# Start-up rework of a graph-convolution kernel: longer raw-gather prologue, earlier source indices, contiguous row loads and weights loaded in pieces

A Trainium2 kernel in raw Bass, reviewed for correctness before it was run.

## The reference

~~~python
import numpy as np
import jax
import jax.numpy as jnp
def _softmax(x, axis=-1):
    return jax.nn.softmax(x, axis=axis)
def _gelu(x):
    return jax.nn.gelu(x, approximate=True)
def _silu(x):
    return jax.nn.silu(x)
def _sigmoid(x):
    return jax.nn.sigmoid(x)
def _layernorm(x, axis=-1, eps=1e-05):
    m = jnp.mean(x, axis=axis, keepdims=True)
    v = jnp.var(x, axis=axis, keepdims=True)
    return (x - m) / jnp.sqrt(v + eps)
def _scatter_add(tgt, idx, src, axis=0):
    return tgt.at[idx].add(src)
def _segment_sum(src, seg, n):
    return jax.ops.segment_sum(src, seg, n)
kernel_name = 'mk_gnn_resnorm_d1_gnn_r8_0c96a6'
def setup_inputs(seed: int=0):
    np.random.seed(seed)
    _w = jnp.asarray
    def _rec_inputs():
        import jax
        import jax.numpy as jnp
        _gk = jax.random.key(seed)
        x = -0.0006008 + 1.001 * jax.random.normal(jax.random.fold_in(_gk, 1), (6250, 128), jnp.float32)
        src = jax.random.randint(jax.random.fold_in(_gk, 2), (200000,), 0, 6250, jnp.int32)
        dst = jax.random.randint(jax.random.fold_in(_gk, 3), (200000,), 0, 6250, jnp.int32)
        _o = jnp.argsort(dst, stable=True)
        src = src[_o]
        dst = dst[_o]
        edge_type_65 = jax.random.randint(jax.random.fold_in(_gk, 12), (200000,), 0, 65, jnp.int32)
        return (x, src, dst, edge_type_65)
    x, src, dst, edge_type_65 = _rec_inputs()
    def _L0_gnn_setup():
        import jax, jax.numpy as jnp
        import numpy as np
        EPS = 1e-05
        key = jax.random.key(seed)
        ks = jax.random.split(key, 10)
        N, E, F_IN, F_OUT, R = (2500, 80000, 128, 128, 65)
        x = jax.random.normal(ks[0], (N, F_IN), dtype=jnp.float32)
        edge_index = jax.random.randint(ks[1], (2, E), 0, N, dtype=jnp.int64)
        edge_type = jax.random.randint(ks[2], (E,), 0, R, dtype=jnp.int64)
        s = 1.0 / np.sqrt(F_IN)
        W_rel = jax.random.normal(ks[3], (R, F_IN, F_OUT), dtype=jnp.float32) * s
        W_root = jax.random.normal(ks[4], (F_IN, F_OUT), dtype=jnp.float32) * s
        bias = jax.random.normal(ks[5], (F_OUT,), dtype=jnp.float32) * s
        W_res = jax.random.normal(ks[6], (F_IN, F_OUT), dtype=jnp.float32) * s
        b_res = jax.random.normal(ks[7], (F_OUT,), dtype=jnp.float32) * s
        gamma = jnp.ones((F_OUT,), dtype=jnp.float32)
        beta = jnp.zeros((F_OUT,), dtype=jnp.float32)
        return {'x': x, 'edge_index': edge_index, 'edge_type': edge_type, 'W_rel': W_rel, 'W_root': W_root, 'bias': bias, 'W_res': W_res, 'b_res': b_res, 'gamma': gamma, 'beta': beta}
    _L0_gnn_all = _L0_gnn_setup()
    _L0_gnn_in = {k: v for k, v in _L0_gnn_all.items() if k in ('W_rel', 'W_root', 'bias', 'W_res', 'b_res', 'gamma', 'beta')}
    del _L0_gnn_all
    return {'x': x, 'src': src, 'dst': dst, 'edge_type_65': edge_type_65, 'L0_gnn_W_rel': _L0_gnn_in['W_rel'], 'L0_gnn_W_root': _L0_gnn_in['W_root'], 'L0_gnn_bias': _L0_gnn_in['bias'], 'L0_gnn_W_res': _L0_gnn_in['W_res'], 'L0_gnn_b_res': _L0_gnn_in['b_res'], 'L0_gnn_gamma': _L0_gnn_in['gamma'], 'L0_gnn_beta': _L0_gnn_in['beta']}
def reference(x, src, dst, edge_type_65, L0_gnn_W_rel, L0_gnn_W_root, L0_gnn_bias, L0_gnn_W_res, L0_gnn_b_res, L0_gnn_gamma, L0_gnn_beta):
    import jax
    import jax.numpy as jnp
    def _L0_gnn_ref(x, edge_index, edge_type, W_rel, W_root, bias, W_res, b_res, gamma, beta):
        import jax, jax.numpy as jnp
        import numpy as np
        EPS = 1e-05
        N, F_in = x.shape
        R = W_rel.shape[0]
        src, dst = (edge_index[0], edge_index[1])
        seg = dst * R + edge_type
        msrc = x[src]
        sums = jax.ops.segment_sum(msrc, seg, num_segments=N * R).reshape(N, R, F_in)
        cnt = jax.ops.segment_sum(jnp.ones_like(seg, dtype=x.dtype), seg, num_segments=N * R).reshape(N, R, 1)
        agg = sums / jnp.maximum(cnt, 1.0)
        conv = jnp.einsum('nri,rio->no', agg, W_rel) + x @ W_root + bias
        h = conv + x @ W_res + b_res
        mean = h.mean(axis=0)
        var = jnp.mean(jnp.square(h - mean), axis=0)
        h = (h - mean) * jax.lax.rsqrt(var + EPS) * gamma + beta
        return jax.nn.relu(h)
    edge_index = jnp.stack([src, dst])
    x = _layernorm(x + _L0_gnn_ref(x, edge_index, edge_type_65, L0_gnn_W_rel, L0_gnn_W_root, L0_gnn_bias, L0_gnn_W_res, L0_gnn_b_res, L0_gnn_gamma, L0_gnn_beta), axis=-1)
    return x
_drawn_inputs = setup_inputs
def setup_inputs(seed=0):
    import zlib
    import numpy as np
    out = dict(_drawn_inputs(seed))
    spreads = {'L0_gnn_gamma': (1.0, 0.2), 'L0_gnn_beta': (0.0, 0.1)}
    factors = {}
    for name, (base, spread) in spreads.items():
        noise = np.random.default_rng([zlib.crc32(name.encode()), seed]).standard_normal(out[name].shape)
        drawn = base * np.exp(spread * noise) if base else spread * noise
        out[name] = jnp.asarray(drawn.astype(out[name].dtype))
    for name, factor in factors.items():
        out[name] = (out[name] * factor).astype(out[name].dtype)
    return out
~~~

## The kernel before

This version passed the check below.

Parts that the change does not touch are left out, as marked.

~~~python
from contextlib import ExitStack
import concourse.bass as bass
from concourse import mybir
import numpy as np
F32 = mybir.dt.float32
F32R = mybir.dt.float32r
BF16 = mybir.dt.bfloat16
F16 = mybir.dt.float16
I32 = mybir.dt.int32
ALU = mybir.AluOpType
ACT = mybir.ActivationFunctionType
AX = mybir.AxisListType
ENG = mybir.EngineType
P = 128
GC = 16
TC = 128
SLOTS = 6
WIN = 72
HALO = 64
SB = 16
RING = 18
NOH = 10
NPS = 6
SP_FIRST = 110
SP_EVERY = 72
SP_LOAD = 182
NSX = 2
XS_AHEAD = 6
HI_AHEAD = 12
LO_AHEAD = 4
UP = 6
CMAX = 12
PE_CMP = 70
DVE_READ = 36
DVE_SEG = 40
DVE_CMP = 76
DVE_SUM = 94
DVE_W = 96
WARM = 20
DROWS = 3
PE_ROWS = 108
DVE_COLS = 114
PE_OFFS = 116
DVE_OFFS = 122
SCALE = 27720.0
EPS = 1e-5
NODES = "the sources are numbers of nodes"
CLAMPED = "the offsets are clamped to the aggregation region when they are made"
def ceil_div(a, b):
    return -(-a // b)
def gnn(nc, x, src, dst, et, w_rel, w_root, bias, w_res, b_res, gamma, beta, out):
    N, F = x.shape
    E = src.shape[0]
    R = w_rel.shape[0]
    assert F == P and w_rel.shape[1] == P and w_rel.shape[2] == P
    NCH = ceil_div(E, P)
    ELAST = E - (NCH - 1) * P
    G = ceil_div(NCH, GC)
    NPAIR = G // 2
    NTL = ceil_div(NCH, TC)
    NR = NCH - (NTL - 1) * TC
    GT = TC // GC
    GLAST = ceil_div(NR, GC)
    assert G % 2 == 0 and NTL >= 2 and NPAIR >= 3 and 0 < ELAST < P
    W6 = SLOTS * R
    OW = (SLOTS + 1) * R + 1
    GN = WIN + SLOTS
    PREG = 2 * GN * R
    XT = N // P
    NREM = N - XT * P
    assert XT % 4 == 0 and 0 < NREM
    XPIECE = XT // 4
    NROOT = XT // 4 + 1
    IW = OW // 3
    assert OW == 3 * IW
    HB = 2 * IW
    NBLK = ceil_div(N, HB)
    HW = 2 * HALO + P
    EW = HALO + P
    GK = 2048
    NGK = E // GK
    GREM = E - NGK * GK
    assert ELAST == HALO and HALO % SB == 0
    NT = ceil_div(N, P)
    NLAST = N - (NT - 1) * P
    BG = 7
    assert BG - DROWS == 4
    NB = NT // BG
    assert NB * BG == NT and NB > 3
    BNC = 250
    assert N % BNC == 0
    EARLY = N // BNC - 1
    LAST_G = 2 * (NPAIR - 1)
    xtab = nc.dram_tensor("xtab", (N, 2 * F), F32, kind="Internal").ap()
    hinit = nc.dram_tensor("hinit", (P, N), F32, kind="Internal").ap()
    def last_of_group(c):
        return c % GC == GC - 1 or c == NCH - 1
    by_sp = list(range(SP_FIRST, NCH - 1, SP_EVERY))
    assert all(c % TC for c in by_sp) and SP_FIRST >= RING
    by_pool = [c for c in range(NCH) if c not in by_sp]
    turn_of = {c: n for n, c in enumerate(by_pool)} | {c: n for n, c in enumerate(by_sp)}
    def pair_len(p):
        return min(2 * GC, NCH - p * 2 * GC)
    def row_loads(t):
        return 6 + 3 * t if t < NTL - 1 else 6 + 3 * (NTL - 2) + 7
    with ExitStack() as ctx:
        def sb(name, shape, dt):
            return ctx.enter_context(nc.sbuf_tensor(name, shape, dt))
        def pb(name, shape, dt):
            return ctx.enter_context(nc.psum_tensor(name, shape, dt))
        def sem(name):
            return ctx.enter_context(nc.semaphore(name))
        wsb = sb("wsb", [P, R * F], F32)
        agg = sb("agg", [P, 2 * PREG], F32)
        H = sb("H", [P, N + WIN], F32)
# ... lines 116 to 143 left out
        NFL = 2 * NTL + NTL * GT
# ... lines 145 to 163 left out
        NS = 3
# ... lines 165 to 169 left out
        XST = (XT + 1) * 2 * F
# ... lines 171 to 173 left out
        assert XS0 >= 512 and XN0 >= PREG and XN1 + 512 <= 2 * PREG
        pieces = agg[:, XS0:XN0].rearrange("p (t f) -> p t f", f=2 * F)
        stage = agg[:, XS0:XN0].bitcast(F32R).rearrange("p (t f) -> p t f", f=2 * F)
        xnat = agg[:, XN0:XN1].rearrange("p (t f) -> p t f", f=F)
        rest = agg[:, XN1:2 * PREG]
        head = agg[:, 0:XS0]
        WLO = R - RING
        first_x = wsb[:, WLO * F:R * F].rearrange("p (c f) -> p c f", f=F)
        xTs = [xT, rest[:, 0:512], head[:, 0:512]]
        xin = agg[:, PREG:PREG + NT * P].rearrange("p (t f) -> p t f", f=F)
        oo = [agg[:, PREG + (NT + s * BG) * P:PREG + (NT + (s + 1) * BG) * P].rearrange("p (t f) -> p t f", f=F)
              for s in range(2)]
        assert (NT + 2 * BG) * P <= PREG
# ... lines 187 to 205 left out
        NCMP = 2 * HALO // SB
        NXT = len(xTs)
        assert 2 * NXT == NPS and UP <= NROOT and UP * 4 <= 2 * XPIECE and XPIECE == 4 * NXT and NCMP == 8
        assert UP == NPS and 4 * (NROOT - UP) + 3 <= 2 * GC
        CNT_PAIR = PE_CMP // (2 * GC)
        TURN_PAIR = PE_ROWS // (2 * GC)
# ... lines 212 to 215 left out
        assert PE_CMP + 2 * NCMP <= DVE_SUM and DVE_OFFS // (2 * GC) == TURN_PAIR and PE_ROWS % (2 * GC) > 10
        def pair_of_count(t):
            return (t - 1) * TC // (2 * GC) + CNT_PAIR
        def pair_of_turn(t):
            return (t - 1) * TC // (2 * GC) + TURN_PAIR
        rows_in = sem("rows_in")
        x_in = [sem(f"x_in{s}") for s in range(5)]
        w_in = sem("w_in")
        wroot_in = sem("wroot_in")
        small_in = sem("small_in")
        cleared = sem("cleared")
        consts = sem("consts")
        hi_rdy = sem("hi_rdy")
        lo_rdy = sem("lo_rdy")
# ... lines 230 to 242 left out
        turn_ps = sem("turn_ps")
        colsT_rdy = sem("colsT_rdy")
        offc_rdy = sem("offc_rdy")
        off_ps = sem("off_ps")
        offs_rdy = sem("offs_rdy")
        oh_rdy = sem("oh_rdy")
        gath = [sem(f"gath{s}") for s in range(RING)]
        sgath = [sem(f"sgath{s}") for s in range(NSX)]
        snum_in = [sem(f"snum_in{s}") for s in range(2)]
        xs_rdy = sem("xs_rdy")
        agg_ps = sem("agg_ps")
        evac = sem("evac")
        root_tr = sem("root_tr")
# ... lines 256 to 309 left out
        def rows_ps(b, t):
            return last_banks[2 * (b % NS) + t // 4][:, t % 4 * P:(t % 4 + 1) * P]
        def col(c, n=1):
            return cols[:, c:c + n]
        def tc(c):
            return tcol[:, c:c + 1]
        def colvec(a):
            return a.rearrange("(p a) -> p a", a=1)
        def registers(ap, engine, hi):
            return nc.values_load_multi_w_load_instructions(
                ap, engines=[engine], min_val=0, max_val=hi, skip_runtime_bounds_check_because=CLAMPED)[1]
# ... lines 321 to 331 left out
        GMM = ceil_div(R, 4)
# ... lines 333 to 337 left out
        @block.sync
        def _(sp):
            def load_rows(t):
                a, n = t * TC * P, TC * P
                def rows(vec, lo, hi):
                    return vec[lo:hi].rearrange("(c e) -> c e", e=P)
                def spans(vec, lo, m):
                    return bass.AP(tensor=vec.tensor, offset=vec.offset + lo, ap=[[P, m], [1, HW]])
                if t == 0:
                    sp.dma_start(dend[:], dst[E - 1:E].rearrange("(a e) -> a e", a=1).to_broadcast([P, 1])).then_inc(rows_in, 16)
                if t < NTL - 1:
                    sp.dma_start(srcr[:], rows(src, a, a + n)).then_inc(rows_in, 16)
                    for tile, vec in ((dsth, dst), (eth, et)):
                        if t == 0:
                            sp.dma_start(tile[0:1, HALO:HW], vec[0:HW - HALO].rearrange("(a e) -> a e", a=1)).then_inc(rows_in, 16)
                            sp.dma_start(tile[1:TC, :], spans(vec, P - HALO, TC - 1)).then_inc(rows_in, 16)
                        else:
                            sp.dma_start(tile[:], spans(vec, a - HALO, TC)).then_inc(rows_in, 16)
                    return
                m = NR - 1
                b = a + m * P
                sp.dma_start(srcr[0:m, :], rows(src, a, b)).then_inc(rows_in, 16)
                sp.dma_start(srcr[m:m + 1, 0:ELAST], src[b:E].rearrange("(a e) -> a e", a=1)).then_inc(rows_in, 16)
                for tile, vec in ((dsth, dst), (eth, et)):
                    sp.dma_start(tile[0:m, :], spans(vec, a - HALO, m)).then_inc(rows_in, 16)
                    sp.dma_start(tile[m:NR, 0:P], rows(vec, b - HALO, E)).then_inc(rows_in, 16)
                sp.dma_start(dsth[m:m + 1, P:HW], dpad[0:1, :]).then_inc(rows_in, 16)
            sp.wait_ge(cleared, 3)
            load_rows(0)
            sp.wait_ge(rows_in, 16 * row_loads(0))
            for q in range(4):
                lo, hi = q * XPIECE, (q + 1) * XPIECE
                sp.dma_start(xnat[:, lo:hi, :], x[0:XT * P, :].rearrange("(p t) f -> p t f", t=XT)[:, lo:hi, :]
                             ).then_inc(x_in[q], 16)
            sp.wait_ge(cleared, 4)
            sp.dma_start(xnat[0:NREM, XT, :], x[XT * P:N, :]).then_inc(x_in[4], 16)
            for q in range(5):
                sp.wait_ge(lo_rdy, q + 1)
                sp.wait_ge(hi_rdy, q + 1)
                if q < 4:
                    lo, hi = q * XPIECE, (q + 1) * XPIECE
                    sp.dma_start(xtab[0:XT * P, :].rearrange("(p t) f -> p t f", t=XT)[:, lo:hi, :],
                                 pieces[:, lo:hi, :]).then_inc(tab_out if q < 3 else tab_rest, 16)
                else:
                    sp.dma_start(xtab[XT * P:N, :], pieces[0:NREM, XT, :]).then_inc(tab_rest, 16)
            sp.dma_start(wsb[:, 0:WLO * F].rearrange("p (r f) -> p r f", f=F),
                         w_rel[0:WLO].rearrange("r p f -> p r f")).then_inc(w_in, 16)
            def numbers(n):
                c = by_sp[n]
                sp.dma_start(snum[n % 2][:], src[c * P:(c + 1) * P].rearrange("(a e) -> a e", a=1)
                             ).then_inc(snum_in[n % 2], 16)
            def gather_rows(n):
                s = n % NSX
# ... lines 391 to 396 left out
                        skip_runtime_bounds_check_because=NODES)[1]
                    for i in range(4):
                        sp.dma_start(xf[s][q + i:q + i + 1, :], xtab[bass.ds(nodes[i], 1), :]
                                     ).then_inc(sgath[s], 16)
            sp.wait_ge(raw_free, 1)
            load_rows(1)
            sp.wait_ge(first_lo, RING)
            sp.dma_start(wsb[:, WLO * F:R * F].rearrange("p (r f) -> p r f", f=F),
                         w_rel[WLO:R].rearrange("r p f -> p r f")).then_inc(w_in, 16)
            numbers(0)
            sp.wait_ge(up_h, UP)
            sp.wait_ge(root_h, NROOT - UP)
            sp.dma_start(hinit, H[:, 0:N]).then_inc(hinit_out, 16)
            sp.wait_ge(tab_out, 16 * 3)
            sp.wait_ge(tab_rest, 16 * 2)
# ... lines 412 to 423 left out
            def general():
# ... lines 425 to 427 left out
                def one_chunk(i, n):
                    sp.wait_ge(g_turn, i + 1)
                    sp.sem_inc(sp_turn)
                    for k, a in enumerate((src, dst, et)):
                        sp.dma_start(gint[0:n, k:k + 1],
                                     a[bass.ds(i * P, n)].rearrange("(p a) -> p a", a=1)).then_inc(g_in, 16)
                    def block(j, m, lo):
                        sp.wait_ge(g_used, i * (NGK + 1) + j + 1)
# ... lines 436 to 447 left out
            both_paths(sp, fast, general)
            def rows(a, b, n):
                return a[b * BG * P:b * BG * P + n * P, :].rearrange("(t p) f -> p t f", p=P)
            for b in range(NB):
# ... lines 452 to 454 left out
                if b < NB - 1:
                    sp.dma_start(rows(out, b, BG), oo[s]).then_inc(o_out[s], 16)
                else:
                    sp.dma_start(rows(out, b, BG - 1), oo[s][:, 0:BG - 1, :]).then_inc(o_out[s], 16)
                    sp.dma_start(out[(NT - 1) * P:N, :], oo[s][0:NLAST, BG - 1, :]).then_inc(o_out[s], 16)
            sp.wait_ge(o_out[(NB - 1) % 2], 16 * ((NB + 1) // 2 + 1))
            sp.wait_ge(o_out[NB % 2], 16 * (NB // 2))
        @block.gpsimd
        def _(pool):
            nc.gpsimd.memset(dsth[:, 0:P], -1).then_inc(cleared, 1)
            nc.gpsimd.memset(eth[:, 0:P], 0).then_inc(cleared, 1)
            nc.gpsimd.iota(dpad[:], [[1, P]], base=N + 100, channel_multiplier=0).then_inc(cleared, 1)
            nc.gpsimd.memset(xnat[:, XT, :], 0.0).then_inc(cleared, 1)
            nc.gpsimd.memset(ones[:], 1.0).then_inc(consts, 1)
            pool.wait_ge(consts, 1)
# ... lines 470 to 480 left out
            nc.gpsimd.affine_select(out=sell[1][:, GLAST - 1:GLAST], in_=ones[:, 0:1], compare_op=ALU.is_equal,
                                    fill=0.0, base=1 - NR, pattern=[[0, 1]], channel_multiplier=1).then_inc(consts, 1)
            nc.gpsimd.memset(H[:, N:N + WIN], 0.0).then_inc(consts, 1)
            nc.gpsimd.iota(iota3[:], [[IW, 3], [1, IW + 1]], base=0, channel_multiplier=0,
                           allow_small_or_imprecise_dtypes=True).then_inc(consts, 1)
            nc.gpsimd.memset(rest, 0.0).then_inc(consts, 1)
            nc.gpsimd.memset(head, 0.0).then_inc(consts, 1)
            pool.wait_ge(src_rdy, 1)
            for c in range(RING):
                pool.indirect_dma_start(
                    out=first_x[:, c, :], out_offset=None, in_=x,
                    in_offset=bass.IndirectOffsetOnAxis(ap=srcT[0][:, c:c + 1], axis=0)).then_inc(gath[c], 16)
            pool.wait_ge(tab_out, 16 * 3)
            pool.wait_ge(tab_rest, 16 * 2)
            for n in range(RING, len(by_pool)):
                c = by_pool[n]
                t, k = c // TC, c % TC
                if k == 0:
                    pool.wait_ge(colsT_rdy, t + 1)
                pool.wait_ge(agg_ps, by_pool[n - RING] + 2)
                pool.indirect_dma_start(
                    out=xg[n % RING][:], out_offset=None, in_=xtab.bitcast(F32R),
                    in_offset=bass.IndirectOffsetOnAxis(ap=srcT[t % 2][:, k:k + 1], axis=0)).then_inc(gath[n % RING], 16)
            def fast():
                pass
            def general():
                def one_chunk(i, n):
                    pool.wait_ge(g_in, 48 * (i + 1))
                    pool.sem_inc(pool_turn)
                    pool.indirect_dma_start(
                        out=gx[:], out_offset=None, in_=x,
                        in_offset=bass.IndirectOffsetOnAxis(ap=gint[:, 0:1], axis=0)).then_inc(g_x, 16)
                each_chunk(pool, one_chunk)
            both_paths(pool, fast, general)
        @block.tensor
        def _(pe):
            def sum_matches(t, j):
# ... lines 518 to 523 left out
                for g in range(h * SB // 8, (h + 1) * SB // 8):
                    for back in range(2):
# ... lines 526 to 530 left out
                        ins = nc.tensor.matmul(tally[:].rearrange("p (k e) -> p k e", e=P), identb[:], rows,
                                               start=(j == 0 and g == 0 and back == 0),
                                               stop=(j == NCMP - 1 and g == SB // 4 - 1 and back == 1))
                ins.then_inc(cmp_used, 1)
            def turn_rows(t):
                pe.wait_ge(rows_rdy, t + 1)
# ... lines 537 to 541 left out
                if t >= 1:
                    nc.tensor.transpose(turn[:, 2 * P:3 * P], srcf[:], ident[:])
                nc.tensor.matmul(turn[:, 3 * P:3 * P + 1], sel[:], tc(T_B), start=True, stop=True).then_inc(turn_ps, 1)
            def turn_offsets(t):
                pe.wait_ge(offc_rdy, t + 1)
# ... lines 547 to 550 left out
            def root_transpose(b):
# ... lines 552 to 564 left out
                for k in range(n):
                    ins = nc.tensor.transpose(root_bank(b)[0][:, k * P:(k + 1) * P], xnat[:, 4 * b + k, :], ident[:])
                ins.then_inc(root_tr, 1)
            def root_product(b):
                n = 4 if b < NROOT - 1 else 1
# ... lines 570 to 574 left out
                    pe.wait_ge(root_h, b - UP)
                pe.wait_ge(root_xT, b + 1)
                nc.tensor.matmul(root_bank(b)[1][:, 0:n * P], wsum[:], root_x(b)[:, 0:n * P], start=True,
                                 stop=True).then_inc(root_ps, 1)
            def aggregate(c):
                n, o = turn_of[c], c % NOH
                if c < RING:
                    pe.wait_ge(first_lo, c + 1)
                elif c in by_sp:
                    pe.wait_ge(xs_rdy, n + 1)
                else:
                    pe.wait_ge(gath[n % RING], 16 * (n // RING + 1))
                pe.wait_ge(oh_rdy, c + 1)
                if c < NXT:
                    pe.wait_ge(root_xT, UP - NXT + c + 1)
                elif c < NPS:
                    pe.wait_ge(up_h, UP - NPS + c + 1)
                else:
# ... lines 593 to 599 left out
                if carried:
                    o = (c - 1) % NOH
                    for part in range(2):
                        rows = rows_in_sbuf(c - 1)[:, part * F:(part + 1) * F]
                        ins = nc.tensor.matmul(ps[c % NPS][:, 0:R + 1], rows, onehot[o][:, W6:W6 + R + 1], start=False,
                                               stop=(part == 1))
                ins.then_inc(agg_ps, 1)
            def pair_rhs(p, r):
                a = (p % 2) * PREG
                return agg[:, a:a + PREG].rearrange("f (r g n) -> f r g n", r=R, g=2)[:, r, :, 0:WIN]
            def transform(p, lo, hi):
                if lo == 0:
                    pe.wait_ge(evac, min((p + 1) * 2 * GC, NCH))
                    if p == 0:
                        pe.wait_ge(w_in, 32)
                    if p == 1:
                        pe.wait_ge(root_h, NROOT - UP)
                    if p >= 2:
                        pe.wait_ge(h_add, 2 * (p - 1))
                    for t in range(1, NTL):
                        if p == pair_of_turn(t):
                            pe.wait_ge(offs_rdy, t + 1)
                        if p == pair_of_count(t):
                            pe.wait_ge(count_rdy, t + 1)
                o = tb[p % 2][:, 0:2 * WIN].rearrange("o (g n) -> o g n", g=2)
                for r in range(lo, hi):
                    ins = nc.tensor.matmul(o, wsb[:, r * F:(r + 1) * F], pair_rhs(p, r), start=(r == 0), stop=(r == R - 1))
                if hi == R:
                    ins.then_inc(trans_ps, 1)
            pe.wait_ge(consts, 7)
            pe.wait_ge(srcf_rdy, 1)
            nc.tensor.transpose(turn[:, 2 * P:3 * P], srcf[:], ident[:]).then_inc(src_ps, 1)
            sum_matches(0, 0)
            sum_matches(0, 1)
# ... lines 634 to 674 left out
            pe.wait_ge(h_add, 2 * (NPAIR - 2))
            nc.tensor.matmul(tb[(NPAIR - 1) % 2][0:1, 0:1], col(BAD), ones[:, 0:1], start=True, stop=True).then_inc(bad_ps, 1)
            def fast():
                transform(NPAIR - 1, 0, R)
            def general():
                def one_chunk(i, n):
                    pe.wait_ge(g_x, 16 * (i + 1))
                    nc.tensor.transpose(tb[0][:, 0:P], gx[:], ident[:]).then_inc(g_tr, 1)
                    pe.wait_ge(g_xT, i + 1)
                    for q in range(GMM):
# ... lines 685 to 711 left out
        def _(act):
            def evacuate(c, off):
                p, g = c // (2 * GC), c // GC
                n = SLOTS + 1 if last_of_group(c) else SLOTS
                act.wait_ge(agg_ps, c + 1)
                if c % GC:
                    act.wait_ge(evac, c)
                if c % (2 * GC) == 0 and p >= 2:
                    act.wait_ge(trans_ps, p - 1)
                nc.scalar.activation(agg_group(g)[:, bass.ds(off, n), :],
                                     ps[c % NPS][:, 0:n * R].rearrange("f (n r) -> f n r", r=R), ACT.Copy).then_inc(evac, 1)
            def round_rows(n):
                act.wait_ge(sgath[n % NSX], 16 * P * (n // NSX + 1))
                if n >= 1:
                    act.wait_ge(agg_ps, by_sp[n - 1] + 2)
                nc.scalar.activation(xs[:], xf[n % NSX][:], ACT.Copy).then_inc(xs_rdy, 1)
            def root_copy(b):
                n = 4 if b < NROOT - 1 else 1
                act.wait_ge(root_tr, b + 1)
                if NXT <= b < UP:
                    act.wait_ge(root_ps, b - NXT + 1)
                if b >= UP:
                    act.wait_ge(root_ps, b - 1)
                nc.scalar.activation(root_x(b)[:, 0:n * P], root_bank(b)[0][:, 0:n * P], ACT.Copy).then_inc(root_xT, 1)
            def root_up(b):
                act.wait_ge(root_ps, b + 1)
                o, i = root_nodes(b)
                nc.scalar.activation(o, i, ACT.Identity, bias=col(BSUM), scale=1.0).then_inc(up_h, 1)
            def split(q):
                lo, hi = (q * XPIECE, (q + 1) * XPIECE) if q < 4 else (XT, XT + 1)
                act.wait_ge(x_in[q], 16)
                nc.scalar.activation(stage[:, lo:hi, 0:F], xnat[:, lo:hi, :], ACT.Copy).then_inc(hi_rdy, 1)
            def first_rows(c):
                act.wait_ge(gath[c], 16)
                nc.scalar.activation(xg[c][:, 0:F], first_x[:, c, :], ACT.Copy).then_inc(first_hi, 1)
            act.wait_ge(consts, 1)
            nc.scalar.activation(cols[:, 15:16], ones[:, 0:1], ACT.Copy)
            act.wait_ge(rows_in, 16 * row_loads(0))
            nc.scalar.dma_start(wroot[:], w_root).then_inc(wroot_in, 16)
            nc.scalar.dma_start(wres[:], w_res).then_inc(wroot_in, 16)
            for c, a in ((B_BIAS, bias), (B_RES, b_res), (GAM, gamma), (BET, beta)):
                nc.scalar.dma_start(col(c), colvec(a)).then_inc(small_in, 16)
            act.wait_ge(cleared, 4)
            for q in range(5):
                split(q)
            act.wait_ge(consts, 11)
            root_copy(0)
            root_copy(1)
            first_rows(0)
# ... lines 761 to 773 left out
            for c in range(4, HI_AHEAD):
                first_rows(c)
            act.wait_ge(tab_out, 16 * 3)
            offs = ()
            for c in range(NCH):
                t, k = c // TC, c % TC
                if k == 0:
                    act.wait_ge(offs_rdy, t + 1)
                if c % 4 == 0:
                    offs = registers(offrow[t % 2][0:1, k:k + 4], ENG.Activation, WIN - 1)
                if c == 2 * GC:
                    act.wait_ge(root_tr, NROOT)
                    act.wait_ge(root_ps, NROOT)
                    act.wait_ge(tab_rest, 16 * 2)
                evacuate(c, offs[c % 4])
                if c + XS_AHEAD in by_sp:
                    round_rows(turn_of[c + XS_AHEAD])
                if c + HI_AHEAD < RING:
                    first_rows(c + HI_AHEAD)
                if c % 4 == 0 and UP + c // 4 < NROOT:
                    root_copy(UP + c // 4)
            def fast():
                pass
            def general():
                def one_chunk(i, n):
                    act.wait_ge(g_tr, i + 1)
                    nc.scalar.activation(gxT[:], tb[0][:, 0:P], ACT.Copy).then_inc(g_xT, 1)
                each_chunk(act, one_chunk)
            both_paths(act, fast, general)
            act.wait_ge(norm_rdy, 1)
            nc.scalar.activation(col(STD), col(STD), ACT.Sqrt).then_inc(std_rdy, 1)
            act.wait_ge(norm_rdy, 2)
            def relu(b):
                h = H[:, b * BG * P:(b + 1) * BG * P]
                nc.scalar.activation(h, h, ACT.Relu, bias=col(SHF), scale=col(SCL)).then_inc(relu_rdy, 1)
            def root_of(b):
                act.wait_ge(lv_rdy, b + 1)
                nc.scalar.activation(lrs[:, b % NS, 1, :], lrs[:, b % NS, 0, :], ACT.Sqrt).then_inc(lstd_rdy, 1)
            def scale_rows(b):
                act.wait_ge(lnorm_rdy, b + 1)
                if b >= 2:
                    act.wait_ge(o_out[b % 2], 16 * (b // 2))
                for t in range(BG - DROWS):
                    n = NLAST if b * BG + t == NT - 1 else P
                    ins = nc.scalar.activation(oo[b % 2][0:n, t, :], rows_ps(b, t)[0:n, :], ACT.Identity,
                                               bias=lrs[0:n, b % NS, 3, t:t + 1], scale=lrs[0:n, b % NS, 2, t:t + 1])
                ins.then_inc(o_rdy, 1)
            relu(0)
            relu(1)
# ... lines 823 to 830 left out
        def _(dve):
            steps = [0]
            def step(ins):
                ins.then_inc(dstep, 1)
                steps[0] += 1
                return steps[0]
            def split(q):
                lo, hi = (q * XPIECE, (q + 1) * XPIECE) if q < 4 else (XT, XT + 1)
                dve.wait_ge(hi_rdy, q + 1)
                nc.vector.tensor_tensor(stage[:, lo:hi, F:2 * F], xnat[:, lo:hi, :], stage[:, lo:hi, 0:F],
                                        ALU.subtract).then_inc(lo_rdy, 1)
            def first_rest(c):
                dve.wait_ge(first_hi, c + 1)
                nc.vector.tensor_tensor(xg[c][:, F:2 * F], first_x[:, c, :], xg[c][:, 0:F],
                                        ALU.subtract).then_inc(first_lo, 1)
            def rows_of(t):
                d = dsth[:, HALO:EW]
                dve.wait_ge(rows_in, 16 * row_loads(t))
                if t >= 1:
                    dve.wait_ge(turn_ps, t)
                    dve.wait_ge(off_ps, t)
                nc.vector.tensor_tensor(tc(T_NEXT), dsth[:, EW:EW + 1], dend[:], ALU.min)
                nc.vector.tensor_tensor(tc(T_LAST), dsth[:, EW - 1:EW], dend[:], ALU.min)
                b_at = step(nc.vector.tensor_copy(tc(T_B), dsth[:, HALO:HALO + 1]))
                ins = nc.vector.tensor_copy(srcf[:], srcr[:])
                if t == 0:
                    ins.then_inc(srcf_rdy, 1)
                nc.vector.tensor_tensor(low[:], dsth[:, HALO + 1:EW + 1], d, ALU.is_lt)
                wide_at = step(nc.vector.tensor_tensor(wide[:], dsth[:, 0:P], d, ALU.is_ge))
                dve.wait_ge(dstep, b_at)
                prod_at = step(nc.vector.tensor_scalar(prod[:], dsth[:], tc(T_B), float(R), ALU.subtract, ALU.mult))
                rise_at = step(nc.vector.tensor_tensor(tc(T_RISE), tc(T_NEXT), tc(T_B), ALU.subtract))
                return wide_at, prod_at, rise_at
# ... lines 864 to 910 left out
            def columns_of(t):
                s = t % 2
                dve.wait_ge(turn_ps, t + 1)
                if t >= 2:
                    dve.wait_ge(agg_ps, TC * (t - 1))
                nc.vector.tensor_copy(vT[s][:], turn[:, 0:P])
                ins = nc.vector.tensor_copy(segT[s][:], turn[:, P:2 * P])
                if t >= 1:
                    ins = nc.vector.tensor_copy(srcT[s][:], turn[:, 2 * P:3 * P])
                ins.then_inc(colsT_rdy, 1)
                at = step(nc.vector.tensor_copy(tc(T_BG), turn[:, 3 * P:3 * P + 1]))
                dve.wait_ge(dstep, at)
# ... lines 923 to 927 left out
            def offsets_of(t):
                s, lo, hi = t % 2, t * GT, (t + 1) * GT
                dve.wait_ge(off_ps, t + 1)
                if t >= 2:
                    dve.wait_ge(evac, TC * (t - 1))
                nc.vector.tensor_copy(offrow[s][:], turn[0:1, 0:P])
                nc.vector.tensor_copy(brow[0:1, lo:hi], turn[0:1, P:P + GT])
# ... lines 935 to 941 left out
            def one_hot(c):
# ... lines 943 to 945 left out
                if c >= NOH:
                    dve.wait_ge(agg_ps, c - NOH + 2)
                nc.vector.tensor_scalar(onehot[o][:].rearrange("p (a b) -> p a b", a=3), iota3[:, :, 0:IW], segT[t % 2][:, k:k + 1], vT[t % 2][:, k:k + 1],
                                        ALU.is_equal, ALU.mult).then_inc(oh_rdy, 1)
            def root_add(b):
                dve.wait_ge(root_ps, b + 1)
                o, i = root_nodes(b)
                nc.vector.tensor_scalar(o, i, col(BSUM), None, ALU.add).then_inc(root_h, 1)
            def add_group(g):
                p, s = g // 2, g % 2
# ... lines 956 to 965 left out
                                               op1=ALU.mult).then_inc(h_tmp, 1)
                dve.wait_ge(h_tmp, g + 1)
                h = H[:, bass.ds(base, WIN)]
                nc.vector.scalar_tensor_tensor(out=h, in0=tmph[:, s, :], scalar=1.0 / SCALE, in1=h, op0=ALU.mult,
                                               op1=ALU.add).then_inc(h_add, 1)
            nc.vector.memset(flags[:, NFL:NFL + 1], 0.0)
            dve.wait_ge(consts, 7)
            nc.vector.tensor_reduce(notlast[:, 0:1], sell[0][:], AX.X, ALU.add)
            at = step(nc.vector.tensor_reduce(notlast[:, 1:2], sell[1][:], AX.X, ALU.add))
            dve.wait_ge(dstep, at)
            at = step(nc.vector.tensor_scalar(notlast[:], notlast[:], -1.0, 1.0, ALU.mult, ALU.add))
            dve.wait_ge(dstep, at)
            low_at, seg_at = segments_of(0, *rows_of(0))
            nc.vector.tensor_copy(identb[:], ident[:]).then_inc(identb_rdy, 1)
            dve.wait_ge(src_ps, 1)
            nc.vector.tensor_copy(srcT[0][:], turn[:, 2 * P:3 * P]).then_inc(src_rdy, 1)
            dve.wait_ge(dstep, seg_at)
            for q in range(HALO // SB):
                compare(0, 2 * q)
                compare(0, 2 * q + 1)
                split(q)
                if q == 1:
                    dve.wait_ge(small_in, 64)
                    dve.wait_ge(wroot_in, 32)
                    bsum_at = step(nc.vector.tensor_tensor(col(BSUM), col(B_BIAS), col(B_RES), ALU.add))
                    nc.vector.tensor_tensor(wsum[:], wroot[:], wres[:], ALU.add).then_inc(wsum_rdy, 1)
            split(4)
            count(0)
# ... lines 994 to 997 left out
            offsets_of(0)
            dve.wait_ge(consts, 9)
            dve.wait_ge(dstep, bsum_at)
            for c in range(NCH):
                p, i, t, k = c // (2 * GC), c % (2 * GC), c // TC, c % TC
                one_hot(c)
                if c + LO_AHEAD < RING:
                    first_rest(c + LO_AHEAD)
                if 6 <= c < 6 + 4 * (NROOT - UP) and c % 4 == 2:
                    root_add(UP + (c - 6) // 4)
                if p >= 2 and i in (6, 10):
                    add_group(2 * (p - 2) + (i == 10))
                if t + 1 < NTL:
# ... lines 1011 to 1024 left out
                if c == NCH - GC:
                    dve.wait_ge(offs_rdy, NTL)
                    at = step(nc.vector.tensor_reduce(tcol[:, 10:11], flags[:], AX.X, ALU.max))
                    dve.wait_ge(dstep, at)
                    nc.vector.tensor_scalar(col(BAD), tcol[:, 10:11], 0.0, None, ALU.is_gt).then_inc(bad_rdy, 1)
            dve.wait_ge(bad_ps, 1)
            nc.vector.tensor_copy(flag[:], tb[(NPAIR - 1) % 2][0:1, 0:1]).then_inc(flag_rdy, 1)
            def block_stats(lo, hi):
                for c in range(lo, hi):
                    nc.vector.bn_stats(bst[:, c, :], H[:, c * BNC:(c + 1) * BNC]).then_inc(bn_step, 1)
# ... lines 1035 to 1043 left out
            def general():
                NST = 8
                dve.wait_ge(agg_ps, NCH)
                dve.wait_ge(evac, NCH)
                dve.wait_ge(g_hin, 16)
# ... lines 1049 to 1054 left out
                def one_chunk(i, n):
# ... lines 1056 to 1084 left out
                    for q in range(GMM):
                        dve.wait_ge(g_mm, i * GMM + q + 1)
                        m = min(4, R - 4 * q)
                        for k in range(m):
# ... lines 1089 to 1099 left out
                            if k == m - 1:
                                ins.then_inc(g_st, 1)
                            else:
                                ins.then_inc(g_msg, 1)
                                a += 1
                    dve.wait_ge(g_st, (i + 1) * GMM)
# ... lines 1106 to 1140 left out
            def scale_last_rows(b):
# ... lines 1142 to 1144 left out
                for t in range(BG - DROWS, BG):
                    n = NLAST if b * BG + t == NT - 1 else P
                    ins = nc.vector.tensor_scalar(oo[b % 2][0:n, t, :], rows_ps(b, t)[0:n, :], lrs[0:n, b % NS, 2, t:t + 1],
                                                  lrs[0:n, b % NS, 3, t:t + 1], ALU.mult, ALU.add)
                ins.then_inc(d_rdy, 1)
            step = [0]
            def tail():
                step[0] = 0
                k0 = N // BNC
                dve.wait_ge(bn_step, k0)
                nc.vector.bn_aggr(col(MV, 2), bst[:].rearrange("p c s -> p (c s)")).then_inc(bn_step, 1)
                dve.wait_ge(bn_step, k0 + 1)
                nc.vector.tensor_scalar(col(STD), col(MV + 1), EPS, None, ALU.add).then_inc(norm_rdy, 1)
# ... lines 1158 to 1180 left out
_INS = ['x', 'src', 'dst', 'edge_type_65', 'L0_gnn_W_rel', 'L0_gnn_W_root', 'L0_gnn_bias', 'L0_gnn_W_res',
        'L0_gnn_b_res', 'L0_gnn_gamma', 'L0_gnn_beta']
def kernel(**inputs):
# ... lines 1184 to 1189 left out
    for name in _INS:
        a = _np.ascontiguousarray(inputs[name])
        arrays[f"in_{name}_dram"] = a
        args.append(nc.dram_tensor(f"in_{name}_dram", a.shape, _mybir.dt.from_np(a.dtype), kind="ExternalInput").ap())
    args.append(nc.dram_tensor("out_0_dram", inputs["x"].shape, _mybir.dt.float32, kind="ExternalOutput").ap())
# ... lines 1195 to 1198 left out
~~~

## The change

The change shortens the start-up phase. Source numbers get their own semaphore and are transposed before the other row work, so the first gathers can start sooner. Forty chunks instead of eighteen are gathered straight from `x` into the still-empty tail of the weight buffer, so the main loop can run longer before it needs the split table `xtab`. The weight tail then arrives in three pieces as chunks free their columns, the overlapping row spans become plain 128-wide row loads, and the small parameter loads move to the SP queue.

~~~diff
--- before.py
+++ after.py
@@ -18,8 +18,9 @@
 WIN = 72
 HALO = 64
 SB = 16
 RING = 18
+NRAW = 40
 NOH = 10
 NPS = 6
 SP_FIRST = 110
 SP_EVERY = 72
@@ -95,15 +96,15 @@
     hinit = nc.dram_tensor("hinit", (P, N), F32, kind="Internal").ap()
     def last_of_group(c):
         return c % GC == GC - 1 or c == NCH - 1
     by_sp = list(range(SP_FIRST, NCH - 1, SP_EVERY))
-    assert all(c % TC for c in by_sp) and SP_FIRST >= RING
+    assert all(c % TC for c in by_sp) and SP_FIRST >= NRAW
     by_pool = [c for c in range(NCH) if c not in by_sp]
     turn_of = {c: n for n, c in enumerate(by_pool)} | {c: n for n, c in enumerate(by_sp)}
     def pair_len(p):
         return min(2 * GC, NCH - p * 2 * GC)
     def row_loads(t):
-        return 6 + 3 * t if t < NTL - 1 else 6 + 3 * (NTL - 2) + 7
+        return 7 + 5 * t if t < NTL - 1 else 7 + 5 * (NTL - 2) + 7
     with ExitStack() as ctx:
         def sb(name, shape, dt):
             return ctx.enter_context(nc.sbuf_tensor(name, shape, dt))
         def pb(name, shape, dt):
@@ -176,9 +177,11 @@
         stage = agg[:, XS0:XN0].bitcast(F32R).rearrange("p (t f) -> p t f", f=2 * F)
         xnat = agg[:, XN0:XN1].rearrange("p (t f) -> p t f", f=F)
         rest = agg[:, XN1:2 * PREG]
         head = agg[:, 0:XS0]
-        WLO = R - RING
+        WLO = R - NRAW
+        WCUTS = (0,) + (25, 38, 52) + (R,)
+        assert WCUTS[1] == WLO and RING <= NRAW < TC
         first_x = wsb[:, WLO * F:R * F].rearrange("p (c f) -> p c f", f=F)
         xTs = [xT, rest[:, 0:512], head[:, 0:512]]
         xin = agg[:, PREG:PREG + NT * P].rearrange("p (t f) -> p t f", f=F)
         oo = [agg[:, PREG + (NT + s * BG) * P:PREG + (NT + (s + 1) * BG) * P].rearrange("p (t f) -> p t f", f=F)
@@ -218,10 +221,11 @@
             return (t - 1) * TC // (2 * GC) + CNT_PAIR
         def pair_of_turn(t):
             return (t - 1) * TC // (2 * GC) + TURN_PAIR
         rows_in = sem("rows_in")
+        src_in = sem("src_in")
         x_in = [sem(f"x_in{s}") for s in range(5)]
-        w_in = sem("w_in")
+        w_in = [sem(f"w_in{i}") for i in range(len(WCUTS) - 1)]
         wroot_in = sem("wroot_in")
         small_in = sem("small_in")
         cleared = sem("cleared")
         consts = sem("consts")
@@ -245,8 +249,9 @@
         offc_rdy = sem("offc_rdy")
         off_ps = sem("off_ps")
         offs_rdy = sem("offs_rdy")
         oh_rdy = sem("oh_rdy")
+        raw = [sem(f"raw{c}") for c in range(NRAW)]
         gath = [sem(f"gath{s}") for s in range(RING)]
         sgath = [sem(f"sgath{s}") for s in range(NSX)]
         snum_in = [sem(f"snum_in{s}") for s in range(2)]
         xs_rdy = sem("xs_rdy")
@@ -340,38 +345,42 @@
             def load_rows(t):
                 a, n = t * TC * P, TC * P
                 def rows(vec, lo, hi):
                     return vec[lo:hi].rearrange("(c e) -> c e", e=P)
-                def spans(vec, lo, m):
-                    return bass.AP(tensor=vec.tensor, offset=vec.offset + lo, ap=[[P, m], [1, HW]])
                 if t == 0:
+                    sp.dma_start(srcr[:], rows(src, a, a + n)).then_inc(src_in, 16)
                     sp.dma_start(dend[:], dst[E - 1:E].rearrange("(a e) -> a e", a=1).to_broadcast([P, 1])).then_inc(rows_in, 16)
+                    sp.wait_ge(cleared, 3)
                 if t < NTL - 1:
-                    sp.dma_start(srcr[:], rows(src, a, a + n)).then_inc(rows_in, 16)
+                    if t >= 1:
+                        sp.dma_start(srcr[:], rows(src, a, a + n)).then_inc(rows_in, 16)
                     for tile, vec in ((dsth, dst), (eth, et)):
                         if t == 0:
-                            sp.dma_start(tile[0:1, HALO:HW], vec[0:HW - HALO].rearrange("(a e) -> a e", a=1)).then_inc(rows_in, 16)
-                            sp.dma_start(tile[1:TC, :], spans(vec, P - HALO, TC - 1)).then_inc(rows_in, 16)
+                            sp.dma_start(tile[0:1, HALO:P], vec[0:HALO].rearrange("(a e) -> a e", a=1)).then_inc(rows_in, 16)
+                            sp.dma_start(tile[1:TC, 0:P], rows(vec, HALO, n - HALO)).then_inc(rows_in, 16)
                         else:
-                            sp.dma_start(tile[:], spans(vec, a - HALO, TC)).then_inc(rows_in, 16)
+                            sp.dma_start(tile[:, 0:P], rows(vec, a - HALO, a - HALO + n)).then_inc(rows_in, 16)
+                        sp.dma_start(tile[:, P:HW], rows(vec, a + HALO, a + HALO + n)).then_inc(rows_in, 16)
                     return
                 m = NR - 1
                 b = a + m * P
                 sp.dma_start(srcr[0:m, :], rows(src, a, b)).then_inc(rows_in, 16)
                 sp.dma_start(srcr[m:m + 1, 0:ELAST], src[b:E].rearrange("(a e) -> a e", a=1)).then_inc(rows_in, 16)
                 for tile, vec in ((dsth, dst), (eth, et)):
-                    sp.dma_start(tile[0:m, :], spans(vec, a - HALO, m)).then_inc(rows_in, 16)
-                    sp.dma_start(tile[m:NR, 0:P], rows(vec, b - HALO, E)).then_inc(rows_in, 16)
+                    sp.dma_start(tile[0:NR, 0:P], rows(vec, a - HALO, E)).then_inc(rows_in, 16)
+                    sp.dma_start(tile[0:m, P:HW], rows(vec, a + HALO, E)).then_inc(rows_in, 16)
                 sp.dma_start(dsth[m:m + 1, P:HW], dpad[0:1, :]).then_inc(rows_in, 16)
-            sp.wait_ge(cleared, 3)
             load_rows(0)
-            sp.wait_ge(rows_in, 16 * row_loads(0))
             for q in range(4):
                 lo, hi = q * XPIECE, (q + 1) * XPIECE
                 sp.dma_start(xnat[:, lo:hi, :], x[0:XT * P, :].rearrange("(p t) f -> p t f", t=XT)[:, lo:hi, :]
                              ).then_inc(x_in[q], 16)
             sp.wait_ge(cleared, 4)
             sp.dma_start(xnat[0:NREM, XT, :], x[XT * P:N, :]).then_inc(x_in[4], 16)
+            sp.dma_start(wroot[:], w_root).then_inc(wroot_in, 16)
+            sp.dma_start(wres[:], w_res).then_inc(wroot_in, 16)
+            for c, a in ((B_BIAS, bias), (B_RES, b_res), (GAM, gamma), (BET, beta)):
+                sp.dma_start(col(c), colvec(a)).then_inc(small_in, 16)
             for q in range(5):
                 sp.wait_ge(lo_rdy, q + 1)
                 sp.wait_ge(hi_rdy, q + 1)
                 if q < 4:
@@ -380,9 +389,9 @@
                                  pieces[:, lo:hi, :]).then_inc(tab_out if q < 3 else tab_rest, 16)
                 else:
                     sp.dma_start(xtab[XT * P:N, :], pieces[0:NREM, XT, :]).then_inc(tab_rest, 16)
             sp.dma_start(wsb[:, 0:WLO * F].rearrange("p (r f) -> p r f", f=F),
-                         w_rel[0:WLO].rearrange("r p f -> p r f")).then_inc(w_in, 16)
+                         w_rel[0:WLO].rearrange("r p f -> p r f")).then_inc(w_in[0], 16)
             def numbers(n):
                 c = by_sp[n]
                 sp.dma_start(snum[n % 2][:], src[c * P:(c + 1) * P].rearrange("(a e) -> a e", a=1)
                              ).then_inc(snum_in[n % 2], 16)
@@ -399,11 +408,13 @@
                         sp.dma_start(xf[s][q + i:q + i + 1, :], xtab[bass.ds(nodes[i], 1), :]
                                      ).then_inc(sgath[s], 16)
             sp.wait_ge(raw_free, 1)
             load_rows(1)
-            sp.wait_ge(first_lo, RING)
-            sp.dma_start(wsb[:, WLO * F:R * F].rearrange("p (r f) -> p r f", f=F),
-                         w_rel[WLO:R].rearrange("r p f -> p r f")).then_inc(w_in, 16)
+            for i in range(1, len(WCUTS) - 1):
+                lo, hi = WCUTS[i], WCUTS[i + 1]
+                sp.wait_ge(first_lo, hi - WLO)
+                sp.dma_start(wsb[:, lo * F:hi * F].rearrange("p (r f) -> p r f", f=F),
+                             w_rel[lo:hi].rearrange("r p f -> p r f")).then_inc(w_in[i], 16)
             numbers(0)
             sp.wait_ge(up_h, UP)
             sp.wait_ge(root_h, NROOT - UP)
             sp.dma_start(hinit, H[:, 0:N]).then_inc(hinit_out, 16)
@@ -485,15 +496,15 @@
                            allow_small_or_imprecise_dtypes=True).then_inc(consts, 1)
             nc.gpsimd.memset(rest, 0.0).then_inc(consts, 1)
             nc.gpsimd.memset(head, 0.0).then_inc(consts, 1)
             pool.wait_ge(src_rdy, 1)
-            for c in range(RING):
+            for c in range(NRAW):
                 pool.indirect_dma_start(
                     out=first_x[:, c, :], out_offset=None, in_=x,
-                    in_offset=bass.IndirectOffsetOnAxis(ap=srcT[0][:, c:c + 1], axis=0)).then_inc(gath[c], 16)
+                    in_offset=bass.IndirectOffsetOnAxis(ap=srcT[0][:, c:c + 1], axis=0)).then_inc(raw[c], 16)
             pool.wait_ge(tab_out, 16 * 3)
             pool.wait_ge(tab_rest, 16 * 2)
-            for n in range(RING, len(by_pool)):
+            for n in range(NRAW, len(by_pool)):
                 c = by_pool[n]
                 t, k = c // TC, c % TC
                 if k == 0:
                     pool.wait_ge(colsT_rdy, t + 1)
@@ -577,14 +588,14 @@
                 nc.tensor.matmul(root_bank(b)[1][:, 0:n * P], wsum[:], root_x(b)[:, 0:n * P], start=True,
                                  stop=True).then_inc(root_ps, 1)
             def aggregate(c):
                 n, o = turn_of[c], c % NOH
-                if c < RING:
+                if c < NRAW:
                     pe.wait_ge(first_lo, c + 1)
                 elif c in by_sp:
                     pe.wait_ge(xs_rdy, n + 1)
                 else:
-                    pe.wait_ge(gath[n % RING], 16 * (n // RING + 1))
+                    pe.wait_ge(gath[n % RING], 16 * ((n - NRAW) // RING + 1))
                 pe.wait_ge(oh_rdy, c + 1)
                 if c < NXT:
                     pe.wait_ge(root_xT, UP - NXT + c + 1)
                 elif c < NPS:
@@ -609,10 +620,8 @@
                 return agg[:, a:a + PREG].rearrange("f (r g n) -> f r g n", r=R, g=2)[:, r, :, 0:WIN]
             def transform(p, lo, hi):
                 if lo == 0:
                     pe.wait_ge(evac, min((p + 1) * 2 * GC, NCH))
-                    if p == 0:
-                        pe.wait_ge(w_in, 32)
                     if p == 1:
                         pe.wait_ge(root_h, NROOT - UP)
                     if p >= 2:
                         pe.wait_ge(h_add, 2 * (p - 1))
@@ -622,8 +631,10 @@
                         if p == pair_of_count(t):
                             pe.wait_ge(count_rdy, t + 1)
                 o = tb[p % 2][:, 0:2 * WIN].rearrange("o (g n) -> o g n", g=2)
                 for r in range(lo, hi):
+                    if p == 0 and r in WCUTS:
+                        pe.wait_ge(w_in[WCUTS.index(r)], 16)
                     ins = nc.tensor.matmul(o, wsb[:, r * F:(r + 1) * F], pair_rhs(p, r), start=(r == 0), stop=(r == R - 1))
                 if hi == R:
                     ins.then_inc(trans_ps, 1)
             pe.wait_ge(consts, 7)
@@ -741,18 +752,15 @@
                 lo, hi = (q * XPIECE, (q + 1) * XPIECE) if q < 4 else (XT, XT + 1)
                 act.wait_ge(x_in[q], 16)
                 nc.scalar.activation(stage[:, lo:hi, 0:F], xnat[:, lo:hi, :], ACT.Copy).then_inc(hi_rdy, 1)
             def first_rows(c):
-                act.wait_ge(gath[c], 16)
-                nc.scalar.activation(xg[c][:, 0:F], first_x[:, c, :], ACT.Copy).then_inc(first_hi, 1)
+                act.wait_ge(raw[c], 16)
+                if c >= RING:
+                    act.wait_ge(agg_ps, c - RING + 2)
+                nc.scalar.activation(xg[c % RING][:, 0:F], first_x[:, c, :], ACT.Copy).then_inc(first_hi, 1)
             act.wait_ge(consts, 1)
             nc.scalar.activation(cols[:, 15:16], ones[:, 0:1], ACT.Copy)
-            act.wait_ge(rows_in, 16 * row_loads(0))
-            nc.scalar.dma_start(wroot[:], w_root).then_inc(wroot_in, 16)
-            nc.scalar.dma_start(wres[:], w_res).then_inc(wroot_in, 16)
-            for c, a in ((B_BIAS, bias), (B_RES, b_res), (GAM, gamma), (BET, beta)):
-                nc.scalar.dma_start(col(c), colvec(a)).then_inc(small_in, 16)
-            act.wait_ge(cleared, 4)
+            act.wait_ge(cleared, 3)
             for q in range(5):
                 split(q)
             act.wait_ge(consts, 11)
             root_copy(0)
@@ -787,9 +795,9 @@
                     act.wait_ge(tab_rest, 16 * 2)
                 evacuate(c, offs[c % 4])
                 if c + XS_AHEAD in by_sp:
                     round_rows(turn_of[c + XS_AHEAD])
-                if c + HI_AHEAD < RING:
+                if c + HI_AHEAD < NRAW:
                     first_rows(c + HI_AHEAD)
                 if c % 4 == 0 and UP + c // 4 < NROOT:
                     root_copy(UP + c // 4)
             def fast():
@@ -840,9 +848,9 @@
                 nc.vector.tensor_tensor(stage[:, lo:hi, F:2 * F], xnat[:, lo:hi, :], stage[:, lo:hi, 0:F],
                                         ALU.subtract).then_inc(lo_rdy, 1)
             def first_rest(c):
                 dve.wait_ge(first_hi, c + 1)
-                nc.vector.tensor_tensor(xg[c][:, F:2 * F], first_x[:, c, :], xg[c][:, 0:F],
+                nc.vector.tensor_tensor(xg[c % RING][:, F:2 * F], first_x[:, c, :], xg[c % RING][:, 0:F],
                                         ALU.subtract).then_inc(first_lo, 1)
             def rows_of(t):
                 d = dsth[:, HALO:EW]
                 dve.wait_ge(rows_in, 16 * row_loads(t))
@@ -851,11 +859,10 @@
                     dve.wait_ge(off_ps, t)
                 nc.vector.tensor_tensor(tc(T_NEXT), dsth[:, EW:EW + 1], dend[:], ALU.min)
                 nc.vector.tensor_tensor(tc(T_LAST), dsth[:, EW - 1:EW], dend[:], ALU.min)
                 b_at = step(nc.vector.tensor_copy(tc(T_B), dsth[:, HALO:HALO + 1]))
-                ins = nc.vector.tensor_copy(srcf[:], srcr[:])
-                if t == 0:
-                    ins.then_inc(srcf_rdy, 1)
+                if t >= 1:
+                    nc.vector.tensor_copy(srcf[:], srcr[:])
                 nc.vector.tensor_tensor(low[:], dsth[:, HALO + 1:EW + 1], d, ALU.is_lt)
                 wide_at = step(nc.vector.tensor_tensor(wide[:], dsth[:, 0:P], d, ALU.is_ge))
                 dve.wait_ge(dstep, b_at)
                 prod_at = step(nc.vector.tensor_scalar(prod[:], dsth[:], tc(T_B), float(R), ALU.subtract, ALU.mult))
@@ -968,18 +975,20 @@
                 h = H[:, bass.ds(base, WIN)]
                 nc.vector.scalar_tensor_tensor(out=h, in0=tmph[:, s, :], scalar=1.0 / SCALE, in1=h, op0=ALU.mult,
                                                op1=ALU.add).then_inc(h_add, 1)
             nc.vector.memset(flags[:, NFL:NFL + 1], 0.0)
+            dve.wait_ge(src_in, 16)
+            nc.vector.tensor_copy(srcf[:], srcr[:]).then_inc(srcf_rdy, 1)
             dve.wait_ge(consts, 7)
             nc.vector.tensor_reduce(notlast[:, 0:1], sell[0][:], AX.X, ALU.add)
             at = step(nc.vector.tensor_reduce(notlast[:, 1:2], sell[1][:], AX.X, ALU.add))
             dve.wait_ge(dstep, at)
             at = step(nc.vector.tensor_scalar(notlast[:], notlast[:], -1.0, 1.0, ALU.mult, ALU.add))
             dve.wait_ge(dstep, at)
+            dve.wait_ge(src_ps, 1)
+            nc.vector.tensor_copy(srcT[0][:], turn[:, 2 * P:3 * P]).then_inc(src_rdy, 1)
             low_at, seg_at = segments_of(0, *rows_of(0))
             nc.vector.tensor_copy(identb[:], ident[:]).then_inc(identb_rdy, 1)
-            dve.wait_ge(src_ps, 1)
-            nc.vector.tensor_copy(srcT[0][:], turn[:, 2 * P:3 * P]).then_inc(src_rdy, 1)
             dve.wait_ge(dstep, seg_at)
             for q in range(HALO // SB):
                 compare(0, 2 * q)
                 compare(0, 2 * q + 1)
@@ -1000,9 +1009,9 @@
             dve.wait_ge(dstep, bsum_at)
             for c in range(NCH):
                 p, i, t, k = c // (2 * GC), c % (2 * GC), c // TC, c % TC
                 one_hot(c)
-                if c + LO_AHEAD < RING:
+                if c + LO_AHEAD < NRAW:
                     first_rest(c + LO_AHEAD)
                 if 6 <= c < 6 + 4 * (NROOT - UP) and c % 4 == 2:
                     root_add(UP + (c - 6) // 4)
                 if p >= 2 and i in (6, 10):
~~~

## The check

The check is the build for the chip, then a run in the instruction-level simulator with its race detector on. The run must end, and the outputs must be finite and agree with the reference within bounds. The ways it can end:

A. it passes
B. a data race: two accesses to the same memory (SBUF, PSUM or DRAM) that nothing orders, a PSUM bank conflict among them
C. a semaphore race: a wait that different increments can meet, or an increment or clear that is not ordered with a wait and can change what the wait sees
D. deadlock or hang: instructions wait on each other for ever, whether the build finds the cycle, the simulator stops, or the run times out
E. NaN or inf turns up in an output or on the way
F. wrong values: finite, but they differ from the reference by more than the check allows
G. a read of memory that was never written or still holds another tile's data, or an access out of bounds
H. the build refuses the kernel: no space, an operand or instruction that the hardware rules do not allow, or a check of the builder such as low-precision accumulation
I. the chip stops the program with an error

## The review, before the run

Sizes used: NCH=1563, NTL=13, NR=27, ELAST=64, R=65, WLO=25, RING=18, NRAW=40.

**Row loads.** For t=0 there are 1 (`dend`) + 2×3 = 7 increments of `rows_in`. Middle tiles give 1+4 = 5 and the last gives 2+4+1 = 7. `row_loads` returns 7, 7+5t and 69, which matches.
- Contents: row k of `tile[:, 0:P]` starts at a−64+128k and `tile[:, P:HW]` at a+64+128k, which together equal the old 256-wide span.
- Lengths divide: n−128 = 127·128, E−(a−64) = 3456 = 27·128, E−(a+64) = 3328 = 26·128.
- Destinations are disjoint. `sp.wait_ge(cleared, 3)` still precedes every write over the memset halves and the read of `dpad`.

**Source indices.** `srcr` → `src_in` → `srcf` → PE transpose → `src_ps` → `srcT[0]` → `src_rdy`. PE needs only `consts` 7 and `srcf_rdy`, so the earlier DVE wait on `src_ps` closes no cycle. The DVE read of the `turn` bank now comes before `rows_of(0)`. PE next writes that bank in `turn_rows(0)`, behind `rows_rdy`, so there is no bank conflict. `load_rows(1)` overwrites `srcr` only after `raw_free`, which DVE should raise later in its stream.

**xg ring with 40 raw chunks.** ACT writes `xg[c % RING]` after `agg_ps >= c - RING + 2`. Chunk c−18 is last read by the carried matmul in aggregate(c−17), so that value is exact, except at c = 33, where aggregate(16) opens a group without a carried matmul and the value is one more than needed. DVE's half is ordered through `first_hi`. Pool gather n=40 takes slot 4, last held by chunk 22, and waits for `agg_ps` 24. Gather 57 takes slot 3, last held by chunk 39, and waits for 41.

**gath counts.** `gath` now starts at n=40. `(n - NRAW) // RING + 1` gives 1 for 40..57 and 2 for 58, so each wait matches its own increment. `raw[c]` is used once per chunk.

**wsb tail.** `first_x` covers weight columns 25..64. The pieces wait for `first_lo` 13, 27 and 40, exactly the chunks under [25,38), [38,52) and [52,65). `first_lo` follows both the DVE and ACT reads, and ACT waited for the gather. `w_rel[0:25]` lands in disjoint columns. PE waits on `w_in[0..3]` at r=0, 25, 38 and 52.

**Deadlock, the doubtful place.** PE can stop inside `transform(0)` for `w_in[3]`, which needs `first_lo` 40.
- That is `first_rest(39)` at DVE trip 35. Its one-hot needs `agg_ps` 27, and its `first_hi` 40 comes at ACT trip 27, which needs `agg_ps` 28.
- `transform(0)` starts only after `evac` 32, so aggregates 0..31 are already done.
- `load_rows(1)` is issued before SP waits on `first_lo`, so a `rows_of(1)` at `DVE_READ` = 36 is fed.
- ACT's `first_rows(c+12)` needs `agg_ps >= c-4`, and `evacuate(c)` has already seen c+1.

**Moved parameter loads.** SP issues the `wroot`, `wres` and column loads before it waits on `lo_rdy`, and DVE waits for 32 and 64 at q=1. ACT's weaker `cleared` 3 is harmless: its read of `xnat[:, XT, :]` follows `x_in[4]`, which SP issues after `cleared` 4.

**Numerics.** The raw path makes the same hi/lo split as the table, so chunks 18..39 see the same values.

**Resources.** 44 semaphores are added. The visible ones plus a generous guess for the hidden lines give roughly 160 of the 256 on the core that the Trainium skill's overview states, of which some are reserved. Forty gathers in flight put about 360 descriptors on each DMA engine, a modest load.

**Least trust.** The semaphore budget, and any omitted line that still uses scalar `w_in` or aliases wsb columns 25..46.

A 85%, B 4%, C 2%, D 3%, E 0.5%, F 1.5%, G 1%, H 2.5%, I 0.5%
Forecast: A

## The result

The version passed the check. It also gave the right result on a Trainium2 chip.

## Which parts matter

Each of these was run through the same check:

- the change without its part at lines 626 to 844 (from `ins = nc.tensor.matmul(o, wsb[:, r * F:(r + 1) * F], pair_rhs(p, r), s`) of the kernel before: was refused by the build ("IndexError: list index out of range /   line 1205, in kernel: gnn(nc, *args) /   line 839, in gnn: @block.vector")

## Why

The sizes give 1563 chunks. Forty of them are now gathered raw, through a ring of 18 `xg` buffers.

**Reuse of `xg`.** Raw chunk c goes to `xg[c % RING]`, last held by chunk c−18.
- That buffer's last reader is, at the latest, the carried matmul in `aggregate(c - 17)`, which brings `agg_ps` to c−16. This is the value in `act.wait_ge(agg_ps, c - RING + 2)`.
- In the main loop, ACT calls `first_rows(c + HI_AHEAD)` after `evacuate(c)`, which has already seen `agg_ps` at c+1. The explicit wait there asks only for c−4.
- DVE's half follows through `first_hi`.
- Pool's first table gather, n=40, reuses slot 4 after `agg_ps` 24, one carried matmul past chunk 22.

**The part left out.** That run undid every edit between those lines at once: PE's `w_in` waits, ACT's `first_rows` with its call bound, ACT's parameter loads and its waits on `rows_in` and `cleared`, and `first_rest`. It kept DVE's call for all `c + LO_AHEAD < NRAW` but restored `xg[c]` in `first_rest`. Its first index past the ring is 18, reached at DVE trip 14. The build refused it with "IndexError: list index out of range" inside `@block.vector`. This fits `xg[18]` on a list of 18, so with these calls the modulo is needed to build. It stops before any ordering is tested.

**Semaphores of the gathers.** All 40 raw gathers are issued with no wait between them, and each has its own `raw[c]`.
- Had they used `gath[c % RING]`, chunks 0, 18 and 36 could be in flight on one semaphore. The Trainium skill's page "DMA: Bandwidth & Descriptors" says that partial increments of a later transfer can then satisfy the wait for an earlier one (not run here).
- Because `gath` now starts at n=40, PE waits for `16 * ((n - NRAW) // RING + 1)`. For n=40 this is 16.
- The old `n // RING + 1` would ask for 48. Pool comes to gather 58, the next on that slot, only after `agg_ps` 42, while PE would stand at aggregate 40. That would be a deadlock (not run).

**The weight tail.** Raw rows sit in columns 25 to 64 of `wsb`. SP overwrites [25,38), [38,52) and [52,65) after `first_lo` 13, 27 and 40, so each piece waits for the last chunk under it. Waiting for `lo - WLO` instead could overwrite rows not yet read (not run). PE waits on a separate `w_in[i]` at r = 0, 25, 38 and 52. Later pairs need no wait, because PE runs them after pair 0.

**Progress.** In PE's order, aggregates 0 to 31 precede `transform(0)`, because that call waits for `evac` 32. It can then stop for `w_in[3]`, whose load needs `first_lo` 40.
- That increment comes from DVE trip 35. Its one-hot needs `agg_ps` 27, and the matching ACT trip, 27, needs 28. Both are reached by then.
- DVE trip 30 also runs `root_add(12)`, which needs `root_ps` 13. The assertion `4 * (NROOT - UP) + 3 <= 2 * GC` gives 31 against 32, consistent with those products falling inside pair 0. The PE lines that place them are left out.

**Rows.** The loads number 7, then 5 for each of eleven tiles, then 7: 69 in all, as `row_loads` says. Row k of the two halves starts at a−64+128k and a+64+128k, the same data as the old 256-wide span. For tile 0, `srcr` has its own `src_in`, and `rows_of(0)` no longer copies it.

**Not settled.** No run isolates any single wait, so nothing shows which ones bind. Speed is not shown.

## On a chip

This version also gave the right result on a Trainium2 chip, so agreement there is shown by the result itself. A simulator pass alone does not show the real completion order of the forty raw gathers; that the wait values hold in any order is supported by the code (`raw[c]` one per gather, `w_in[i]` one per piece) and by the skill's DMA page. How often the chip run was repeated, and at what speed it ran, is not shown.

## The review in hindsight

The forecast was right. Two steps decided it. The ring count ("Chunk c−18 is last read by the carried matmul in aggregate(c−17), so that value is exact") closed the reuse of `xg`. The trip count behind `w_in[3]` closed the most likely hang.

The deadlock chain has a small gap. It names the one-hot and `first_hi` for DVE trip 35, and `rows_of(1)` at `DVE_READ` = 36, but not `root_add(12)` at trip 30, which waits for `root_ps` 13. The visible assertion on `4 * (NROOT - UP) + 3` was the line to cite. The gap did not change the outcome.

The review also says that "`raw[c]` is used once per chunk" without saying why that matters: the gathers have no waits between them, so up to three would otherwise share a `gath` semaphore. The figure of "about 360 descriptors on each DMA engine" carries the count of a 128-partition direct copy over to an indirect gather, and nothing shown supports that.

The items under least trust, the semaphore budget, a leftover scalar use of `w_in` and an alias of `wsb` columns 25 to 46, were fair doubts about lines not visible. The passing build and run met no failure from any of them.

## What to carry to other kernels

When a prologue grows longer than the ring that it fills, recheck every index into the ring, every reuse wait, and every count that assumed the ring's semaphores began at trip 0. Here the run that undid a part including the modulo in `first_rest` failed at the build with an index error. Give each transfer that is waited for on its own a semaphore that no other transfer in flight raises, because partial increments of two transfers can mix on a shared one. When a borrowed buffer is refilled in pieces, match each piece's wait to the last reader under that piece.
